# A change to a kernel

A Trainium2 kernel in Tile for eight cores. Each change is traced through the code before it is run; then its result is given, and at the end why.

## The inputs

From the reference program:

~~~python
kernel_name = 'mk_vit_tower_postln_d1_tok_img768_r4_9994be'
~~~

The reference program's inputs, by name, type and shape, before any split over the cores:

~~~text
x: bfloat16 [64, 3, 128, 128]
L0_tok_patch_w: bfloat16 [192, 3, 16, 16]
L0_tok_patch_b: bfloat16 [192]
L0_tok_ln_g: bfloat16 [192]
L0_tok_ln_b: bfloat16 [192]
L0_tok_qkv_w: bfloat16 [192, 576]
L0_tok_qkv_b: bfloat16 [576]
L0_tok_proj_w: bfloat16 [192, 192]
L0_tok_proj_b: bfloat16 [192]
L0_tok_ff1_w: bfloat16 [192, 768]
L0_tok_ff1_b: bfloat16 [768]
L0_tok_ff2_w: bfloat16 [768, 192]
L0_tok_ff2_b: bfloat16 [192]
L0_attn_W_qkv: bfloat16 [192, 576]
L0_attn_b_qkv: bfloat16 [576]
L0_attn_W_proj: bfloat16 [192, 192]
L0_attn_b_proj: bfloat16 [192]
L0_attn_W_gp: bfloat16 [192, 49]
L0_attn_alpha: bfloat16 [1]
L0_ffn_gate_w: bfloat16 [16, 192]
L0_ffn_w1: bfloat16 [16, 512, 192]
L0_ffn_w2: bfloat16 [16, 192, 512]
L0_ffn_w3: bfloat16 [16, 512, 192]
L0_ffn_sw1: bfloat16 [1024, 192]
L0_ffn_sw2: bfloat16 [192, 1024]
L0_ffn_sw3: bfloat16 [1024, 192]
~~~

## The kernel

This version passes the check below.

~~~python
from contextlib import ExitStack
import ml_dtypes
import numpy as np
import concourse.bass as bass
from concourse import mybir
from concourse.replica_groups import PhysicalAddress, get_dma_mask_from_physical, logical_to_physical_core_id
BF = mybir.dt.bfloat16
F16 = mybir.dt.float16
F32 = mybir.dt.float32
I32 = mybir.dt.int32
U32 = mybir.dt.uint32
ALU = mybir.AluOpType
ACT = mybir.ActivationFunctionType
AX = mybir.AxisListType
PE_ENG = mybir.EngineType.PE
SP_ENG = mybir.EngineType.SP
DVE_ENG = mybir.EngineType.DVE
ALL = ("core_a", "core_b", "hbm")
NE = 16
NOV = 15
NSLOT = 2048
ROW = 256
def input_shard_spec():
    return {
        "x": (ALL, None, None, None),
        "L0_ffn_w1": (ALL, None, None),
        "L0_ffn_w2": (ALL, None, None),
        "L0_ffn_w3": (ALL, None, None),
        "L0_ffn_sw1": (ALL, None),
        "L0_ffn_sw2": (None, ALL),
        "L0_ffn_sw3": (ALL, None),
    }
def _pe_table():
    n, d = 64, 192
    pos = np.arange(n, dtype=np.float32)[:, None]
    i = np.arange(d // 2, dtype=np.float32)[None, :]
    ang = pos / np.power(np.float32(10000.0), np.float32(2.0) * i / np.float32(d))
    pe = np.zeros((n, d), np.float32)
    pe[:, 0::2] = np.sin(ang)
    pe[:, 1::2] = np.cos(ang)
    return np.concatenate([pe, pe], 0)
def _consts():
    c = np.zeros((128, 128 * 4 + 6), np.float32)
    c[:, :128] = np.eye(128)
    blk = np.full((128, 128), -1e30, np.float32)
    blk[:64, :64] = 0
    blk[64:, 64:] = 0
    c[:, 128:256] = blk
    c[:, 256:384] = np.triu(np.ones((128, 128)), 1)
    c[:, 384:512] = 1.0
    for h in range(6):
        c[16 * h : 16 * h + 16, 512 + h] = 1.0
    return c.astype(ml_dtypes.bfloat16)
F_PE, F_THR, F_64E, F_CB, F_TOK, F_ONE, F_IB, F_I16, F_MH, F_EPS, F_HM = 0, 192, 199, 215, 231, 235, 252, 492, 508, 510, 511
F_N = 517
def _fconsts():
    c = np.zeros((128, F_N), np.float32)
    c[:, F_PE : F_PE + 192] = _pe_table()
    c[:, F_THR : F_THR + 7] = 64.0 * np.arange(1, 8)
    c[:, F_64E : F_64E + 16] = 64.0 * np.arange(16)
    c[:, F_CB : F_CB + 16] = 960.0 - 64.0 * np.arange(16)
    c[:, F_TOK : F_TOK + 4] = np.arange(4)[None] * 128 + np.arange(128)[:, None]
    c[:, F_ONE : F_ONE + 17] = 1.0
    c[:, F_IB : F_IB + 240] = np.repeat(np.arange(15), 16)[None]
    c[:, F_I16 : F_I16 + 16] = np.arange(16)[None]
    c[:, F_MH : F_MH + 2] = 0.5
    c[:, F_EPS] = 1e-5
    for h in range(6):
        c[16 * h : 16 * h + 16, F_HM + h] = 1.0
    return c
def kernel(tc, ins, outs):
    nc = tc.nc
    out = outs[0]
    x_in = ins["x"]
    g = lambda n: ins["L0_" + n][:]
    V, S, P, T = nc.vector, nc.scalar, nc.gpsimd, nc.tensor
    c_dram = nc.inline_tensor(_consts(), name="k_consts")
    f_dram = nc.inline_tensor(_fconsts(), name="k_fconsts")
    R4 = range(4)
    R2 = range(2)
    TS = [slice(t * 128, (t + 1) * 128) for t in R4]
    HS = [slice(h * 256, (h + 1) * 256) for h in R2]
    with ExitStack() as es:
        cst = es.enter_context(tc.sbuf_pool(name="cst", bufs=1))
        wk = es.enter_context(tc.sbuf_pool(name="wk", bufs=4))
        w3 = es.enter_context(tc.sbuf_pool(name="w3", bufs=3))
        sm = es.enter_context(tc.sbuf_pool(name="sm", bufs=4))
        L = es.enter_context(tc.sbuf_pool(name="L", bufs=1))
        dram = es.enter_context(tc.tile_pool(name="dr", bufs=1, space=bass.MemoryType.DRAM))
        ptr = es.enter_context(tc.psum_pool(name="ptr", bufs=2))
        pmm = es.enter_context(tc.psum_pool(name="pmm", bufs=6))
        def tr_ps():
            return ptr.tile([128, 1024], BF, name="trps", tag="trps")
        def mm_ps():
            return pmm.tile([128, 512], F32, name="mmps", tag="mmps")
        def act_set(name):
            tc.keep_in_program_order(S.preload_act_table_set(name))
        NLEXP = "natural_log_exp_and_others"
        GELU = "gelu_apprx_tanh_and_others"
        SILU = "silu_and_others"
        xin = L.tile([128, 3, 1024], BF, name="xin", tag="A")
        def load_x(b, eng):
            eng.dma_start(out=xin[16 * b : 16 * b + 16], in_=x_in[b].rearrange("c (hp pp) q -> hp c (pp q)", pp=8))
        cs = cst.tile([128, 518], BF, name="cs")
        pw = L.tile([96, 2, 768], BF, name="pw", tag="pw")
        fc = cst.tile([128, F_N], F32, name="fc")
        load_x(0, nc.sync)
        load_x(6, nc.gpsimd)
        load_x(1, nc.scalar)
        load_x(2, nc.sync)
        load_x(7, nc.gpsimd)
        load_x(3, nc.scalar)
        load_x(4, nc.sync)
        load_x(5, nc.scalar)
        nc.sync.dma_start(out=pw[:], in_=g("tok_patch_w").rearrange("(s d) c p q -> d s (c p q)", s=2))
        nc.scalar.dma_start(out=cs[:], in_=c_dram[:, :])
        ident, blkmask, tri, ones = (cs[:, i * 128 : (i + 1) * 128] for i in range(4))
        id96 = ident[0:96, 0:96]
        w13n = L.tile([128, 2, 2, 4, 192], BF, name="w13n", tag="nat")
        w2n = L.tile([96, 2, 2, 512], BF, name="w2n", tag="Z")
        xa = L.tile([128, 2816], BF, name="xa", tag="r2")
        xb_ = L.tile([128, 2816], BF, name="xb_", tag="r3")
        s1n, s3n = xa[:, 2048:2240], xa[:, 2240:2432]
        s2n = xa[0:96, 2432:2688].rearrange("p (s i) -> p s i", s=2)
        nc.sync.dma_start(out=w13n[:, 0], in_=g("ffn_w1").rearrange("e (p k) d -> p e (k d)", p=128))
        nc.sync.dma_start(out=w13n[:, 1], in_=g("ffn_w3").rearrange("e (p k) d -> p e (k d)", p=128))
        nc.sync.dma_start(out=s1n, in_=g("ffn_sw1")[:, :])
        nc.sync.dma_start(out=s3n, in_=g("ffn_sw3")[:, :])
        nc.sync.dma_start(out=s2n, in_=g("ffn_sw2").rearrange("(s d) i -> d s i", s=2))
        nc.sync.dma_start(out=fc[:], in_=f_dram[:, :])
        nc.sync.dma_start(out=w2n[:], in_=g("ffn_w2").rearrange("e (s d) i -> d e s i", s=2))
        wA = L.tile([96, 2, 1408], BF, name="wA", tag="r0")
        wB = L.tile([96, 2, 1408], BF, name="wB", tag="r1")
        f1w, qkvw = wA[:, :, 0:768], wA[:, :, 768:1344]
        aqkvw, apw, pjw, gpw = wB[:, :, 0:576], wB[:, :, 576:768], wB[:, :, 768:960], wB[:, :, 960:1009]
        f2w = cst.tile([128, 6, 192], BF, name="f2w")
        gwn = cst.tile([16, 192], BF, name="gwn")
        nc.sync.dma_start(out=f1w, in_=g("tok_ff1_w").rearrange("(s d) f -> d s f", s=2))
        nc.sync.dma_start(out=f2w[:], in_=g("tok_ff2_w").rearrange("(p k) d -> p k d", p=128))
        nc.sync.dma_start(out=qkvw, in_=g("tok_qkv_w").rearrange("(s d) f -> d s f", s=2))
        nc.sync.dma_start(out=pjw, in_=g("tok_proj_w").rearrange("(s d) f -> d s f", s=2))
        nc.sync.dma_start(out=aqkvw, in_=g("attn_W_qkv").rearrange("(s d) f -> d s f", s=2))
        nc.sync.dma_start(out=apw, in_=g("attn_W_proj").rearrange("(s d) f -> d s f", s=2))
        nc.sync.dma_start(out=gpw, in_=g("attn_W_gp").rearrange("(s d) f -> d s f", s=2))
        nc.sync.dma_start(out=gwn[:], in_=g("ffn_gate_w")[:, :])
        def bcast(name, ap, n=192):
            t = cst.tile([128, n], BF, name=name)
            nc.gpsimd.dma_start(out=t[:], in_=ap.partition_broadcast(128))
            return t
        def colvec(name, ap, p, k, pat="(k p) -> p k"):
            t = cst.tile([p, k], BF, name=name)
            with nc.allow_non_contiguous_dma(reason="small bias"):
                nc.gpsimd.dma_start(out=t[:], in_=ap.rearrange(pat, p=p))
            return t
        pb_bc = bcast("pb_bc", g("tok_patch_b"))
        lg_bc = bcast("lg_bc", g("tok_ln_g"))
        lb_bc = bcast("lb_bc", g("tok_ln_b"))
        alpha = cst.tile([128, 1], BF, name="alpha")
        nc.gpsimd.dma_start(out=alpha[:], in_=g("attn_alpha").partition_broadcast(128))
        f1b = colvec("f1b", g("tok_ff1_b"), 128, 6, "(p k) -> p k")
        f2b = colvec("f2b", g("tok_ff2_b"), 96, 2)
        qkvb = colvec("qkvb", g("tok_qkv_b"), 96, 6)
        pjb = colvec("pjb", g("tok_proj_b"), 96, 2)
        aqkvb = colvec("aqkvb", g("attn_b_qkv"), 96, 6)
        apb_bc = bcast("apb_bc", g("attn_b_proj"))
        peb = cst.tile([128, 192], F32, name="peb")
        P.tensor_tensor(out=peb[:], in0=fc[:, F_PE : F_PE + 192], in1=lb_bc[:], op=ALU.add)
        io512 = cst.tile([128, 512], F16, name="io512")
        P.iota(out=io512[:], pattern=[[1, 4], [4, 128]], base=0, channel_multiplier=0, allow_small_or_imprecise_dtypes=True)
        gwt = [cst.tile([128, 128], BF, name=f"gwp{i}") for i in R4]
        for t in R4:
            P.memset(gwt[t][:], 0.0)
        xslot = dram.tile([NSLOT, ROW // 2], F32, name="xslot")
        mhalf = cst.tile([128, 2], F32, name="mhalf")
        P.memset(mhalf[:], -0.5)
        zrow = cst.tile([128, ROW // 2], F32, name="zrow")
        P.memset(zrow[:], 0.0)
        P.memset(zrow[:, 96:97], -1.0)
        xsv = xslot[:, :].rearrange("(j p) c -> p j c", p=128)
        act_set(NLEXP)
        eps = fc[:, F_EPS : F_EPS + 1]
        def rstd(rs, var):
            S.activation(out=rs, in_=var, func=ACT.Ln, bias=eps)
            S.activation(out=rs, in_=rs, func=ACT.Exp, scale=-0.5)
        pwT = L.tile([128, 6, 192], BF, name="pwT", tag="pwT")
        xr = L.tile([128, 3, 8, 8, 16], BF, name="xr", tag="B")
        xT = [xa[:, 0:1024], xa[:, 1024:2048], xb_[:, 0:1024]]
        xT = [a.rearrange("p (h n w) -> p h n w", h=2, w=8) for a in xT]
        for j0 in range(0, 6, 3):
            ps = pmm.tile([128, 1024], BF, name="pps", tag="mmps")
            for j in range(3):
                for s in range(2):
                    T.transpose(out=ps[:, j * 192 + s * 96 : j * 192 + s * 96 + 96],
                                in_=pw[:, s, (j0 + j) * 128 : (j0 + j + 1) * 128], identity=id96)
            V.tensor_copy(out=pwT[:, j0 : j0 + 3, :], in_=ps[:, 0:576].rearrange("p (j d) -> p j d", j=3))
        for c in range(3):
            xs_ = xin[:, c].rearrange("p (pp w q) -> p w pp q", pp=8, w=8)
            V.tensor_copy(out=xr[:, c, 0:5], in_=xs_[:, 0:5])
            S.copy(out=xr[:, c, 5:8], in_=xs_[:, 5:8])
            for hw, en in ((0, V), (1, S)):
                ps = tr_ps() if hw == 0 else pmm.tile([128, 1024], BF, name="xps", tag="mmps")
                for w in range(4):
                    T.transpose(out=ps[:, w * 128 : (w + 1) * 128], in_=xr[:, c, hw * 4 + w].rearrange("p a b -> p (a b)"), identity=ident)
                o = xT[c][:, :, :, hw * 4 : hw * 4 + 4]
                i = ps[:, 0:512].rearrange("p (w bh ph) -> p ph bh w", w=4, ph=2)
                if hw == 0:
                    V.tensor_copy(out=o, in_=i)
                else:
                    S.copy(out=o, in_=i)
        x0T = L.tile([96, 2, 512], BF, name="x0T", tag="X")
        def to_T(dst, src_bf, t, on_act=False):
            ps = tr_ps()
            for s in range(2):
                T.transpose(out=ps[0:96, s * 128 : (s + 1) * 128], in_=src_bf[:, s * 96 : (s + 1) * 96], identity=ident)
            o, i = dst[:, :, TS[t]], ps[0:96, 0:256].rearrange("p (s n) -> p s n", s=2)
            if on_act:
                S.copy(out=o, in_=i)
            else:
                V.tensor_copy(out=o, in_=i)
        def stats(srcs, rs, pool=False):
            mv = sm.tile([128, 2, 2], F32, name="mv")
            sts = []
            for a in srcs:
                sts.append(sm.tile([128, 6], F32, name="st"))
                V.bn_stats(out=sts[-1][:], in_=a)
            for i, st in enumerate(sts):
                V.bn_aggr(out=mv[:, i], in_=st[:])
            if pool:
                ve = sm.tile([128, 2], F32, name="ve")
                V.tensor_scalar(out=ve[:], in0=mv[:, :, 1], scalar1=1e-5, scalar2=None, op0=ALU.add)
                P.tensor_tensor(out=rs[:], in0=ve[:], in1=mhalf[:], op=ALU.pow)
            else:
                rstd(rs[:], mv[:, :, 1])
            return mv
        ea = cst.tile([128, 1], F32, name="ea")
        sa = cst.tile([128, 2], F32, name="sa")
        sq = cst.tile([128, 2], F32, name="sq")
        for h in R2:
            pss = []
            for t in (2 * h, 2 * h + 1):
                ps = mm_ps()
                pss.append(ps)
                T.matmul(ps[:, 0:192], lhsT=ident, rhs=pb_bc[:], start=True, stop=False)
                for j in range(6):
                    c, ph = divmod(j, 2)
                    T.matmul(ps[:, 0:192], lhsT=xT[c][:, ph].rearrange("p n w -> p (n w)")[:, TS[t]],
                             rhs=pwT[:, j, :], start=False, stop=j == 5)
            rs = sm.tile([128, 2], F32, name="rs")
            mv = stats([p[:, 0:192] for p in pss], rs)
            if h == 0:
                tc.keep_in_program_order(S.activation(out=ea[:], in_=alpha[:], func=ACT.Exp, scale=-1.0))
            else:
                act_set(GELU)
            for i in R2:
                t = 2 * h + i
                xe = w3.tile([128, 192], F32, name="xe", tag="sub")
                x0b = wk.tile([128, 192], BF, name="x0b", tag="b192")
                V.scalar_tensor_tensor(out=xe[:], in0=pss[i][:, 0:192], scalar=mv[:, i, 0:1], in1=lg_bc[:], op0=ALU.subtract, op1=ALU.mult)
                V.scalar_tensor_tensor(out=x0b[:], in0=xe[:], scalar=rs[:, i : i + 1], in1=peb[:], op0=ALU.mult, op1=ALU.add)
                to_T(x0T, x0b[:], t, on_act=True)
        w13loc = L.tile([128, 2, 2, 768], BF, name="w13loc", tag="xsT")
        w2loc = L.tile([128, 2, 4, 192], BF, name="w2loc")
        wsl = L.tile([128, 704], BF, name="wsl", tag="pwT")
        ws13loc, ws2loc = wsl[0:96, 0:512], wsl[:, 512:704]
        def moe_shared():
            ps = tr_ps()
            for s in range(2):
                for m, wn in enumerate((s1n, s3n)):
                    T.transpose(out=ps[0:96, (s * 2 + m) * 128 : (s * 2 + m + 1) * 128], in_=wn[:, s * 96 : (s + 1) * 96], identity=ident)
                T.transpose(out=ps[:, 512 + s * 96 : 512 + s * 96 + 96], in_=s2n[:, s, :], identity=id96)
            V.tensor_copy(out=ws13loc, in_=ps[0:96, 0:512])
            V.tensor_copy(out=ws2loc, in_=ps[:, 512:704])
        def moe_weights(e):
            for m in range(2):
                ps = tr_ps()
                for k in range(4):
                    T.transpose(out=ps[:, k * 128 : (k + 1) * 128], in_=w13n[:, m, e, k, 0:128], identity=ident)
                for k in range(4):
                    T.transpose(out=ps[k % 2 * 64 : k % 2 * 64 + 64, 512 + k // 2 * 128 : 640 + k // 2 * 128], in_=w13n[:, m, e, k, 128:192], identity=ident)
                V.tensor_copy(out=w13loc[:, e, m], in_=ps[:, 0:768])
            ps = tr_ps()
            for k in range(4):
                for s in range(2):
                    T.transpose(out=ps[:, k * 192 + s * 96 : k * 192 + s * 96 + 96],
                                in_=w2n[:, e, s, k:512:4], identity=id96)
            V.tensor_copy(out=w2loc[:, e], in_=ps[:, 0:768].rearrange("p (k d) -> p k d", k=4))
        w13 = cst.tile([128, 8, 3072], BF, name="w13")
        w2 = cst.tile([128, 8, 1536], BF, name="w2")
        ws13 = cst.tile([96, 8, 512], BF, name="ws13")
        ws2 = cst.tile([128, 8, 192], BF, name="ws2")
        grp = [list(range(8))]
        def moe_broadcast(e):
            pairs = [(w13[:, :, e * 1536 : (e + 1) * 1536], w13loc[:, e].rearrange("p m i -> p (m i)")),
                     (w2[:, :, e * 768 : (e + 1) * 768], w2loc[:, e].rearrange("p k d -> p (k d)"))]
            if e == 0:
                pairs = [(ws13[:], ws13loc), (ws2[:], ws2loc)] + pairs
            with tc.collective(replica_groups=grp, shared_outs=[a for a, _ in pairs], sems=len(pairs)) as cc:
                for (dst, src), sem in zip(pairs, cc.sems):
                    cc.remote_dma_broadcast_einops(dst, src, remote_sem=sem, repeat="R p f -> S p R f")
                for (dst, src), sem in zip(pairs, cc.sems):
                    cc.wait_inc(sem, 16, acquire=[dst])
        w13f = w13[:].rearrange("p r f -> p (r f)")
        w2f = w2[:].rearrange("p r f -> p (r f)")
        hT = L.tile([128, 6, 512], BF, name="hT", tag="A")
        def ff1(srcT, h):
            for m in range(6):
                ps = mm_ps()
                for s in range(2):
                    T.matmul(ps[:, 0:256], lhsT=f1w[:, s, m:768:6], rhs=srcT[:, s, HS[h]], start=s == 0, stop=s == 1)
                S.activation(out=hT[:, m, HS[h]], in_=ps[:, 0:256], func=ACT.Gelu_apprx_tanh, bias=f1b[:, m : m + 1])
        def evacT(dst, pss, bias, h, eng="VS"):
            for s in R2:
                if eng[s] == "V":
                    V.tensor_scalar(out=dst[:, s, HS[h]], in0=pss[s][0:96, 0:256], scalar1=bias[:, s : s + 1], scalar2=None, op0=ALU.add)
                else:
                    S.activation(out=dst[:, s, HS[h]], in_=pss[s][0:96, 0:256], func=ACT.Identity, bias=bias[:, s : s + 1])
        def ff2(dst, h, res=None, eng="VS"):
            pss = [mm_ps() for s in R2]
            for s in range(2):
                o = pss[s][0:96, 0:256]
                if res is not None:
                    T.matmul(o, lhsT=id96, rhs=res[:, s, HS[h]], start=True, stop=False)
                for m in range(6):
                    T.matmul(o, lhsT=f2w[:, m, s * 96 : (s + 1) * 96], rhs=hT[:, m, HS[h]], start=m == 0 and res is None, stop=m == 5)
            evacT(dst, pss, f2b, h, eng)
        ff1(x0T, 0)
        ff1(x0T, 1)
        moe_shared()
        moe_weights(0)
        moe_broadcast(0)
        act_set(NLEXP)
        yo = L.tile([96, 2, 2, 512], BF, name="yo", tag="r3")
        y1T, oT = yo[:, 0], yo[:, 1]
        for h in R2:
            ff2(y1T, h)
        qk = L.tile([96, 2, 2, 512], BF, name="qk", tag="r2")
        qT, kT = qk[:, 0], qk[:, 1]
        kblk = L.tile([96, 2, 6, 512], BF, name="kblk", tag="B")
        vblk = L.tile([128, 8, 6, 2, 17], BF, name="vblk", tag="pw")
        P.memset(vblk[:], 0.0)
        P.memset(vblk[0:64, :, :, 0, 16:17], 1.0)
        P.memset(vblk[64:128, :, :, 1, 16:17], 1.0)
        KENG = "VVVVPS"
        def qkp(h):
            for s in range(2):
                pk, pq = mm_ps(), mm_ps()
                for k in range(2):
                    T.matmul(pk[0:96, 0:256], lhsT=qkvw[:, k, 192 + s * 96 : 288 + s * 96], rhs=y1T[:, k, HS[h]], start=k == 0, stop=k == 1)
                if h == 0:
                    V.tensor_scalar(out=kT[:, s, HS[h]], in0=pk[0:96, 0:256], scalar1=qkvb[:, 2 + s : 3 + s], scalar2=None, op0=ALU.add)
                else:
                    S.activation(out=kT[:, s, HS[h]], in_=pk[0:96, 0:256], func=ACT.Identity, bias=qkvb[:, 2 + s : 3 + s])
                for k in range(2):
                    T.matmul(pq[0:96, 0:256], lhsT=qkvw[:, k, s * 96 : s * 96 + 96], rhs=y1T[:, k, HS[h]], start=k == 0, stop=k == 1)
                S.activation(out=qT[:, s, HS[h]], in_=pq[0:96, 0:256], func=ACT.Identity, bias=qkvb[:, s : s + 1])
        def kbl(h):
            for s in range(2):
                for c, en in enumerate(KENG):
                    o, i, m = kblk[:, s, c, HS[h]], kT[:, s, HS[h]], fc[0:96, F_HM + c : F_HM + c + 1]
                    if en == "S":
                        S.activation(out=o, in_=i, func=ACT.Copy, scale=m)
                    else:
                        (V if en == "V" else P).tensor_scalar(out=o, in0=i, scalar1=m, scalar2=None, op0=ALU.mult)
        e_bf = [wk.tile([128, 12, 64], BF, name="e_bf") for t in R4]
        exps = []
        def scores(t):
            for s in R2:
                ps = mm_ps()
                for i in range(2):
                    b = 2 * t + i
                    T.matmul(ps[i * 64 : i * 64 + 64, 0:384], lhsT=qT[:, s, b * 64 : (b + 1) * 64], rhs=kblk[:, s, :, b * 64 : (b + 1) * 64], start=True, stop=True)
                mx = sm.tile([128, 6], F32, name="mx")
                sv = ps[:, 0:384].rearrange("p (h k) -> p h k", h=6)
                V.reduce_max(out=mx[:], in_=sv, axis=AX.X)
                sub = w3.tile([128, 6, 64], F32, name="sub")
                V.tensor_tensor(out=sub[:], in0=sv, in1=mx[:].unsqueeze(2).to_broadcast([128, 6, 64]), op=ALU.subtract)
                exps.append(S.activation(out=e_bf[t][:, s * 6 : (s + 1) * 6, :], in_=sub[:], func=ACT.Exp, scale=0.25))
        def vproj(bp):
            ps = mm_ps()
            for hp in range(2):
                for i in range(2):
                    b = bp * 2 + i
                    for k in range(2):
                        T.matmul(ps[hp * 64 : hp * 64 + 64, i * 96 : (i + 1) * 96], lhsT=y1T[:, k, b * 64 : (b + 1) * 64],
                                 rhs=qkvw[:, k, 384:576].rearrange("p (h two d) -> p h two d", two=2, d=16)[:, :, hp, :], start=k == 0, stop=k == 1)
            for hp in range(2):
                sl = slice(hp * 64, hp * 64 + 64)
                S.copy(out=vblk[sl, bp * 2 : bp * 2 + 2, :, hp, 0:16], in_=ps[sl, 0:192].rearrange("p (i h d) -> p i h d", i=2, d=16))
        pT, obs = {}, {}
        def avT(t):
            ps = tr_ps()
            for hp in range(6):
                T.transpose(out=ps[:, hp * 128 : (hp + 1) * 128], in_=e_bf[t][:, 2 * hp : 2 * hp + 2, :].rearrange("p a k -> p (a k)"), identity=ident)
            pT[t] = w3.tile([128, 6, 128], BF, name="pT")
            S.copy(out=pT[t][:], in_=ps[:, 0:768].rearrange("p (h q) -> p h q", h=6))
        def avM(t):
            po = mm_ps()
            for i in range(2):
                for hp in range(6):
                    T.matmul(po[i * 64 : i * 64 + 64, hp * 34 : (hp + 1) * 34], lhsT=pT[t][:, hp, i * 64 : (i + 1) * 64],
                             rhs=vblk[:, 2 * t + i, hp, :, :].rearrange("p a d -> p (a d)"), start=True, stop=True)
            pov = po[:, 0:204].rearrange("p (h d) -> p h d", d=17)
            ri = sm.tile([128, 12, 1], F32, name="ri")
            V.reciprocal(out=ri[:], in_=pov[:, :, 16:17])
            obs[t] = wk.tile([128, 192], BF, name="ob", tag="b192")
            V.tensor_tensor(out=obs[t][:].rearrange("p (h d) -> p h d", d=16), in0=pov[:, :, 0:16], in1=ri[:].to_broadcast([128, 12, 16]), op=ALU.mult)
        def avO(t):
            to_T(oT, obs[t][:], t, on_act=t < 2)
        x1T = L.tile([96, 2, 512], BF, name="x1T", tag="X1")
        def proj(h, eng):
            pss = [mm_ps() for s in R2]
            for s in range(2):
                o = pss[s][0:96, 0:256]
                T.matmul(o, lhsT=id96, rhs=x0T[:, s, HS[h]], start=True, stop=False)
                for k in range(2):
                    T.matmul(o, lhsT=pjw[:, k, s * 96 : (s + 1) * 96], rhs=oT[:, k, HS[h]], start=False, stop=k == 1)
            evacT(x1T, pss, pjbv, h, eng)
        H1o = L.tile([96, 2, 2, 512], BF, name="H1o", tag="r3")
        H1T = H1o[:, 0]
        qkp(0)
        qkp(1)
        kbl(0)
        scores(0)
        kbl(1)
        vproj(0)
        scores(1)
        vproj(1)
        pjbv = cst.tile([96, 2], F32, name="pjbv")
        ps = mm_ps()
        for s in range(2):
            for k in range(2):
                T.matmul(ps[0:96, s : s + 1], lhsT=pjw[:, k, s * 96 : (s + 1) * 96], rhs=qkvb[:, 4 + k : 5 + k], start=k == 0, stop=k == 1)
        V.tensor_tensor(out=pjbv[:], in0=ps[0:96, 0:2], in1=pjb[:], op=ALU.add)
        V.tensor_scalar_add(out=ea[:], in0=ea[:], scalar1=1.0)
        V.reciprocal(out=sa[:, 0:1], in_=ea[:])
        V.tensor_scalar(out=sa[:, 1:2], in0=sa[:, 0:1], scalar1=-1.0, scalar2=1.0, op0=ALU.mult, op1=ALU.add)
        P.tensor_tensor(out=sq[:], in0=sa[:], in1=fc[:, F_MH : F_MH + 2], op=ALU.pow)
        for t in R4:
            P.tensor_copy(out=gwt[t][:, 49:50], in_=sq[:, 0:1])
        avT(0)
        scores(2)
        avM(0)
        avT(1)
        vproj(2)
        vproj(3)
        avO(0)
        scores(3)
        pre = S.preload_act_table_set(GELU)
        tc.keep_in_program_order(pre)
        for d in exps:
            tc.add_manual_dep(pre.ins, d.ins.name, mybir.DependencyInfo(mybir.DependencyClass.NoSync, mybir.DependencyReason.DATA), reason="exponentials first")
        avM(1)
        avT(2)
        avO(1)
        avM(2)
        proj(0, "VS")
        avT(3)
        avO(2)
        avM(3)
        avO(3)
        proj(1, "VV")
        ff1(x1T, 0)
        ff1(x1T, 1)
        act_set(NLEXP)
        ff2(H1T, 0, res=x1T, eng="VV")
        ht = L.tile([128, 4, 2, 2, 128], BF, name="ht", tag="Z")
        scale2 = 192 ** -0.5
        qk2 = L.tile([96, 2, 2, 512], BF, name="qk2", tag="r2")
        q2T, k2T = qk2[:, 0], qk2[:, 1]
        H2T = L.tile([96, 2, 512], BF, name="H2T", tag="X")
        rowf = L.tile([128, 2, 4, ROW // 2], F32, name="rowf", tag="nat")
        rowt = rowf[:].bitcast(BF)
        P.memset(rowf[:, :, :, 98:128], 0.0)
        for k in range(2):
            P.tensor_copy(out=rowf[:, k, :, 96], in_=fc[:, F_TOK : F_TOK + 4])
        def qk2proj(h):
            for s in range(2):
                pq, pk = mm_ps(), mm_ps()
                for k in range(2):
                    T.matmul(pq[0:96, 0:256], lhsT=aqkvw[:, k, s * 96 : s * 96 + 96], rhs=H1T[:, k, HS[h]], start=k == 0, stop=k == 1)
                S.activation(out=q2T[:, s, HS[h]], in_=pq[0:96, 0:256], func=ACT.Identity, bias=aqkvb[:, s : s + 1])
                for k in range(2):
                    T.matmul(pk[0:96, 0:256], lhsT=aqkvw[:, k, 192 + s * 96 : 288 + s * 96], rhs=H1T[:, k, HS[h]], start=k == 0, stop=k == 1)
                V.tensor_scalar(out=k2T[:, s, HS[h]], in0=pk[0:96, 0:256], scalar1=aqkvb[:, 2 + s : 3 + s], scalar2=scale2, op0=ALU.add, op1=ALU.mult)
        v2a = L.tile([128, 2, 2, 192], BF, name="v2a", tag="X1")
        e2, v2, egs, rsm, gps, hps, wbs, pggs = {}, {}, {}, {}, {}, {}, {}, {}
        def g1a(h):
            pgp, psc = gps[h] = mm_ps(), mm_ps()
            for i in R2:
                t = 2 * h + i
                for k in range(2):
                    T.matmul(pgp[:, i * 64 : i * 64 + 49], lhsT=q2T[:, k, TS[t]], rhs=gpw[:, k, :], start=k == 0, stop=k == 1)
            for i in R2:
                t = 2 * h + i
                o = psc[:, i * 128 : 128 + i * 128]
                T.matmul(o, lhsT=ident, rhs=blkmask, start=True, stop=False)
                for k in range(2):
                    T.matmul(o, lhsT=q2T[:, k, TS[t]], rhs=k2T[:, k, TS[t]], start=False, stop=k == 1)
        def g1b(h):
            pgp, psc = gps[h]
            nm = sm.tile([128, 2, 2], F32, name="nm")
            pgp = pgp[:, 0:128].rearrange("p (i e) -> p i e", i=2)[:, :, 0:49]
            V.reduce_max(out=nm[:, 0], in_=pgp, axis=AX.X, negate=True)
            V.reduce_max(out=nm[:, 1], in_=psc[:, 0:256].rearrange("p (i e) -> p i e", i=2), axis=AX.X, negate=True)
            egs[h] = w3.tile([128, 2, 49], F32, name="eg")
            e2[h] = w3.tile([128, 2, 128], F32, name="e2", tag="sub")
            su = sm.tile([128, 2, 2], F32, name="su")
            for i in R2:
                S.activation(out=egs[h][:, i], in_=pgp[:, i], func=ACT.Exp, bias=nm[:, 0, i : i + 1], accum_out=su[:, 0, i : i + 1])
            for i in R2:
                S.activation(out=e2[h][:, i], in_=psc[:, i * 128 : 128 + i * 128], func=ACT.Exp, bias=nm[:, 1, i : i + 1], accum_out=su[:, 1, i : i + 1])
            rsm[h] = sm.tile([128, 2, 2], F32, name="rsm")
            for a in R2:
                V.reciprocal(out=rsm[h][:, a], in_=su[:, a])
                if a == 0:
                    for i in R2:
                        V.tensor_scalar(out=gwt[2 * h + i][:, 0:49], in0=egs[h][:, i], scalar1=rsm[h][:, 0, i : i + 1], scalar2=sq[:, 1:2], op0=ALU.mult, op1=ALU.mult)
        def gv(h):
            pv = mm_ps()
            for i in R2:
                for k in range(2):
                    T.matmul(pv[:, i * 192 : (i + 1) * 192], lhsT=H1T[:, k, TS[2 * h + i]], rhs=wvp[:, k, :], start=k == 0, stop=k == 1)
            v2[h] = v2a[:, h]
            V.tensor_tensor(out=v2[h], in0=pv[:, 0:384].rearrange("p (i d) -> p i d", i=2), in1=bvp[:].unsqueeze(1).to_broadcast([128, 2, 192]), op=ALU.add)
        def gh(h):
            for i in R2:
                ph = hps[2 * h + i] = mm_ps()
                T.matmul(ph[:, 0:192], lhsT=ident, rhs=apb_bc[:], start=True, stop=False)
                for k in range(2):
                    T.matmul(ph[:, k * 96 : (k + 1) * 96], lhsT=H1T[:, k, TS[2 * h + i]], rhs=id96, start=False, stop=False)
        def g2a(h):
            pt = tr_ps()
            for i in R2:
                T.transpose(out=pt[:, i * 128 : (i + 1) * 128], in_=gwt[2 * h + i][:], identity=ident)
            gwT = w3.tile([128, 2, 128], BF, name="gwT", tag="pT")
            S.copy(out=gwT[:], in_=pt[:, 0:256].rearrange("p (i n) -> p i n", i=2))
            pgg = pggs[h] = mm_ps()
            for i in R2:
                T.matmul(pgg[:, i * 128 : (i + 1) * 128], lhsT=gwT[:, i], rhs=gwT[:, i], start=True, stop=True)
        def g2b(h):
            wbs[h] = wk.tile([128, 2, 128], BF, name="wb", tag="e_bf")
            for i in R2:
                V.scalar_tensor_tensor(out=wbs[h][:, i], in0=e2[h][:, i], scalar=rsm[h][:, 1, i : i + 1], in1=pggs[h][:, i * 128 : (i + 1) * 128], op0=ALU.mult, op1=ALU.mult)
            pt = tr_ps()
            for i in R2:
                T.transpose(out=pt[:, i * 128 : (i + 1) * 128], in_=wbs[h][:, i], identity=ident)
            wT = wk.tile([128, 2, 128], BF, name="wT", tag="e_bf")
            V.tensor_copy(out=wT[:], in_=pt[:, 0:256].rearrange("p (i n) -> p i n", i=2))
            for i in R2:
                T.matmul(hps[2 * h + i][:, 0:192], lhsT=wT[:, i], rhs=v2[h][:, i], start=False, stop=True)
        def norm_a(a0, a1, pool=False):
            rs = sm.tile([128, 2], F32, name="rs")
            mv = stats([a0, a1], rs, pool)
            return rs, mv
        def norm_b(o0, o1, a0, a1, rs, mv):
            nb = sm.tile([128, 1], F32, name="nb")
            V.tensor_scalar(out=nb[:], in0=mv[:, 1, 0:1], scalar1=rs[:, 1:2], scalar2=-1.0, op0=ALU.mult, op1=ALU.mult)
            S.activation(out=o1, in_=a1, func=ACT.Identity, scale=rs[:, 1:2], bias=nb[:])
            V.tensor_scalar(out=o0, in0=a0, scalar1=mv[:, 0, 0:1], scalar2=rs[:, 0:1], op0=ALU.subtract, op1=ALU.mult)
        mx8 = cst.tile([128, 4, 8], F32, name="mx8")
        i8 = cst.tile([128, 4, 8], U32, name="i8")
        rsh = {}
        def lna(h):
            rsh[h] = norm_a(hps[2 * h][:, 0:192], hps[2 * h + 1][:, 0:192])
        def lnh(h):
            t = 2 * h
            a = hps[t][:, 0:192], hps[t + 1][:, 0:192]
            norm_b(rowt[:, 0, t, 0:192], rowt[:, 0, t + 1, 0:192], *a, *rsh[h])
            pt = tr_ps()
            for i in R2:
                for s in range(2):
                    T.transpose(out=pt[0:96, s * 256 + i * 128 : s * 256 + (i + 1) * 128], in_=rowt[:, 0, t + i, s * 96 : (s + 1) * 96], identity=ident)
            V.tensor_copy(out=H2T[:, :, HS[h]], in_=pt[0:96, 0:512].rearrange("p (s n) -> p s n", s=2))
            P.tensor_copy(out=rowt[:, 1, t : t + 2, 0:192], in_=rowt[:, 0, t : t + 2, 0:192])
            pg = mm_ps()
            for i in R2:
                for k in range(2):
                    T.matmul(pg[:, i * 16 : (i + 1) * 16], lhsT=H2T[:, k, TS[t + i]], rhs=gT[:, k, :], start=k == 0, stop=k == 1)
            pgs[h] = pg
            for i in R2:
                V.max(out=mx8[:, t + i], in_=pg[:, i * 16 : (i + 1) * 16])
            for i in R2:
                V.max_index(out=i8[:, t + i], in_max=mx8[:, t + i], in_values=pg[:, i * 16 : (i + 1) * 16])
        pgs = {}
        qk2proj(0)
        g1a(0)
        moe_weights(1)
        moe_broadcast(1)
        ff2(H1T, 1, res=x1T)
        wvT = cst.tile([96, 2, 192], BF, name="wvT")
        wvp = cst.tile([96, 2, 192], BF, name="wvp")
        bvp = cst.tile([128, 192], F32, name="bvp")
        pt = tr_ps()
        for k in range(2):
            for s in range(2):
                T.transpose(out=pt[0:96, s * 192 + k * 96 : s * 192 + k * 96 + 96], in_=aqkvw[:, k, 384 + s * 96 : 480 + s * 96], identity=id96)
        V.tensor_copy(out=wvT[:], in_=pt[0:96, 0:384].rearrange("p (s d) -> p s d", s=2))
        ps = mm_ps()
        for k in range(2):
            for s in range(2):
                T.matmul(ps[0:96, k * 192 : (k + 1) * 192], lhsT=wvT[:, s, k * 96 : (k + 1) * 96], rhs=apw[:, s, :], start=s == 0, stop=s == 1)
        V.tensor_copy(out=wvp[:], in_=ps[0:96, 0:384].rearrange("p (k d) -> p k d", k=2))
        ps = mm_ps()
        for s in range(2):
            T.matmul(ps[:, 0:192], lhsT=aqkvb[:, 4 + s : 5 + s].to_broadcast([96, 128]), rhs=apw[:, s, :], start=s == 0, stop=s == 1)
        V.tensor_copy(out=bvp[:], in_=ps[:, 0:192])
        gT = cst.tile([96, 2, 16], BF, name="gT")
        pt = tr_ps()
        for s in range(2):
            T.transpose(out=pt[0:96, s * 16 : (s + 1) * 16], in_=gwn[:, s * 96 : (s + 1) * 96], identity=ident[0:16, 0:16])
        V.tensor_copy(out=gT[:], in_=pt[0:96, 0:32].rearrange("p (s e) -> p s e", s=2))
        g1b(0)
        qk2proj(1)
        g2a(0)
        g1a(1)
        gv(0)
        g1b(1)
        gh(0)
        g2b(0)
        gv(1)
        g2a(1)
        gh(1)
        g2b(1)
        lna(0)
        lnh(0)
        lna(1)
        lnh(1)
        es.enter_context(tc.manual_schedule(engines={PE_ENG, DVE_ENG}))
        oh = cst.tile([128, 2, 4, 16], F32, name="oh")
        i16 = fc[:, F_I16 : F_I16 + 16]
        for k in range(2):
            V.tensor_tensor(out=oh[:, k], in0=i16.unsqueeze(1).to_broadcast([128, 4, 16]),
                            in1=i8[:, :, k].unsqueeze(2).to_broadcast([128, 4, 16]), op=ALU.is_equal)
        msk = cst.tile([128, 4, 16], BF, name="msk")
        V.tensor_tensor(out=msk[:], in0=oh[:, 0], in1=oh[:, 1], op=ALU.add)
        pp = mm_ps()
        mskf = msk[:].rearrange("p t e -> p (t e)")
        T.matmul(pp[:, 0:64], lhsT=tri, rhs=mskf, start=True, stop=False, skip_group_check=True)
        for t in R4:
            T.matmul(pp[:, 16 * (t + 1) : 80], lhsT=ones, rhs=msk[:, t].unsqueeze(1).to_broadcast([128, 4 - t, 16]),
                     start=False, stop=t == 3, skip_group_check=True)
        ex = cst.tile([128, 4, 17], F32, name="ex")
        es_ = sm.tile([128, 4], F32, name="es_")
        for h in R2:
            V.tensor_tensor(out=ex[:, 2 * h : 2 * h + 2, 0:16], in0=pgs[h][:, 0:32].rearrange("p (t e) -> p t e", t=2),
                            in1=mx8[:, 2 * h : 2 * h + 2, 0:1].to_broadcast([128, 2, 16]), op=ALU.subtract)
        V.tensor_tensor(out=ex[:, :, 16], in0=mx8[:, :, 1], in1=mx8[:, :, 0], op=ALU.subtract)
        S.activation(out=ex[:], in_=ex[:], func=ACT.Exp)
        tmp = wk.tile([128, 16, 7], F32, name="tmp", tag="e_bf")
        nov = cst.tile([128, 17], F32, name="nov")
        P.memset(nov[:, 0:1], 0.0)
        ovi = cst.tile([128, 17], F32, name="ovi")
        bb = cst.tile([128, 16], F32, name="bb")
        sl_ = cst.tile([128, 4, 16], F32, name="sl_")
        ps2 = cst.tile([128, 4, 16], F32, name="ps2")
        slf = sm.tile([128, 8], F32, name="slf")
        slu = cst.tile([128, 8], U32, name="slu")
        ppv = pp[:, 0:64].rearrange("p (t e) -> p t e", t=4)
        V.tensor_tensor(out=tmp[:], in0=pp[:, 64:80].unsqueeze(2).to_broadcast([128, 16, 7]),
                        in1=fc[:, F_THR : F_THR + 7].unsqueeze(1).to_broadcast([128, 16, 7]), op=ALU.is_gt)
        V.tensor_tensor(out=ps2[:], in0=ppv, in1=fc[:, F_64E : F_64E + 16].unsqueeze(1).to_broadcast([128, 4, 16]), op=ALU.add)
        V.reduce_sum(out=nov[:, 1:17], in_=tmp[:], axis=AX.X)
        V.reduce_sum(out=es_[:], in_=ex[:, :, 0:16], axis=AX.X)
        V.tensor_tensor_scan(out=ovi[:], data0=fc[:, F_ONE : F_ONE + 17], data1=nov[:], initial=0.0, op0=ALU.mult, op1=ALU.add)
        V.reciprocal(out=rowf[:, 0, :, 97], in_=es_[:])
        V.scalar_tensor_tensor(out=bb[:], in0=ovi[:, 0:16], scalar=64.0, in1=fc[:, F_CB : F_CB + 16], op0=ALU.mult, op1=ALU.add)
        V.tensor_tensor(out=rowf[:, 1, :, 97], in0=ex[:, :, 16], in1=rowf[:, 0, :, 97], op=ALU.mult)
        V.scalar_tensor_tensor(out=sl_[:], in0=ppv, scalar=64.0, in1=bb[:].unsqueeze(1).to_broadcast([128, 4, 16]), op0=ALU.is_ge, op1=ALU.mult)
        V.tensor_tensor(out=sl_[:], in0=sl_[:], in1=ps2[:], op=ALU.add)
        V.tensor_tensor(out=oh[:].rearrange("p k t e -> p k (t e)"), in0=oh[:].rearrange("p k t e -> p k (t e)"),
                        in1=sl_[:].rearrange("p t e -> p (t e)").unsqueeze(1).to_broadcast([128, 2, 64]), op=ALU.mult)
        V.reduce_sum(out=slf[:], in_=oh[:].rearrange("p k t e -> p (k t) e"), axis=AX.X)
        V.tensor_copy(out=slu[:], in_=slf[:])
        ebt = w3.tile([1, 15, 16], F32, name="ebt", tag="sub")
        V.tensor_tensor(out=ebt[:], in0=ovi[0:1, 1:17].unsqueeze(1).to_broadcast([1, 15, 16]),
                        in1=fc[0:1, F_IB : F_IB + 240].rearrange("p (b e) -> p b e", b=15), op=ALU.is_le)
        eb = cst.tile([1, 15], F32, name="eb")
        V.reduce_sum(out=eb[:], in_=ebt[:], axis=AX.X)
        offs = cst.tile([1, 15], I32, name="offs")
        V.tensor_scalar(out=offs[:], in0=eb[:], scalar1=15.0, scalar2=None, op0=ALU.min)
        novi = cst.tile([1, 1], I32, name="novi")
        V.tensor_scalar(out=novi[:], in0=ovi[0:1, 16:17], scalar1=15.0, scalar2=None, op0=ALU.min)
        act_set(SILU)
        nc.sync.dma_start(out=xsv, in_=zrow[:].unsqueeze(1).to_broadcast([128, 16, ROW // 2]))
        scat = []
        for i in range(8):
            k, t = divmod(i, 4)
            d = P.indirect_dma_start(out=xslot[:, :], out_offset=bass.IndirectOffsetOnAxis(ap=slu[:, i : i + 1], axis=0),
                                     in_=rowf[:, k, t, :], in_offset=None)
            for o in scat:
                tc.declare_no_dep(d.ins, o.ins, reason="slots are distinct")
            scat.append(d)
        xs = L.tile([128, 16, ROW // 2], F32, name="xs", tag="A")
        def xread(qt, eng):
            rd = eng.dma_start(out=xs[:, qt * 4 : qt * 4 + 4], in_=xsv[:, qt * 4 : qt * 4 + 4])
            for o in scat:
                tc.add_manual_dep(rd.ins, o.ins.name, mybir.DependencyInfo(mybir.DependencyClass.Sync, mybir.DependencyReason.DATA), reason="slot rows")
            return rd
        def behind(d, o):
            tc.add_manual_dep(d.ins, o.ins.name, mybir.DependencyInfo(mybir.DependencyClass.Sync, mybir.DependencyReason.DATA), reason="order of the loads")
        xread(0, nc.scalar)
        rd2 = xread(2, nc.scalar)
        every = cst.tile([128, 2, 8, 384], BF, name="every")
        P.memset(every[:], 0.0)
        ring = {}
        NR = 6
        RT = ["r0", "r1", "r2", "r3", "nat", "B"]
        def fetch(b, after=None):
            if b >= NOV:
                return
            e = nc.values_load(offs[0:1, b : b + 1], engines=[SP_ENG], min_val=0, max_val=15)
            r = L.tile([128, 2304], BF, name="ring", tag=RT[b % NR])
            d = nc.sync.dma_start(out=r[:, 0:1536], in_=w13f[:, bass.ds(e * 1536, 1536)])
            d2 = nc.sync.dma_start(out=r[:, 1536:2304], in_=w2f[:, bass.ds(e * 768, 768)])
            if after is not None:
                behind(d, after)
                behind(d2, after)
            ring[b] = r
        for b in range(5):
            fetch(b, rd2 if b >= 2 else None)
            if b == 3:
                behind(xread(1, nc.sync), rd2)
                behind(xread(3, nc.sync), rd2)
        yacc = [mm_ps() for _ in range(2)]
        def yv(t):
            return yacc[t // 2][:, (t % 2) * 192 : (t % 2) * 192 + 192]
        for t in R4:
            for s in R2:
                T.matmul(yv(t)[:, s * 96 : (s + 1) * 96], lhsT=H2T[:, s, t:512:4], rhs=id96, start=t % 2 == 0 and s == 0, stop=False, skip_group_check=True)
        hs = L.tile([128, 8, 512], BF, name="hs", tag="B")
        for k in range(8):
            p1 = mm_ps()
            p3 = mm_ps()
            for m, p in ((0, p1), (1, p3)):
                for s in range(2):
                    T.matmul(p[:], lhsT=ws13[:, k, (s * 2 + m) * 128 : (s * 2 + m + 1) * 128], rhs=H2T[:, s, :], start=s == 0, stop=s == 1)
            sl = wk.tile([128, 512], BF, name="sl", tag="e_bf")
            S.activation(out=sl[:], in_=p1[:], func=ACT.Silu)
            V.tensor_tensor(out=hs[:, k], in0=p3[:], in1=sl[:], op=ALU.mult)
        def shared_down(ks):
            for k in ks:
                for t in R4:
                    T.matmul(yv(t), lhsT=hs[:, k, t:512:4], rhs=ws2[:, k, :], start=False, stop=False, skip_group_check=True)
        shared_down(range(6))
        xsT = L.tile([128, 2, NSLOT], BF, name="xsT", tag="xsT")
        xsb = xs[:].bitcast(BF)
        def xst(j0):
            ps = tr_ps()
            for i in R2:
                for r in R2:
                    T.transpose(out=ps[r * 64 : r * 64 + 64, 256 + i * 128 : 384 + i * 128], in_=xsb[:, j0 + i, 128:192], identity=ident)
            for i in R2:
                T.transpose(out=ps[:, i * 128 : (i + 1) * 128], in_=xsb[:, j0 + i, 0:128], identity=ident)
            S.copy(out=xsT[:, :, j0 * 128 : (j0 + 2) * 128], in_=ps[:, 0:512].rearrange("p (s n) -> p s n", s=2))
        order = [0, 8, 1, 2, 9, 3, 10, 4, 11, 5, 12, 6, 7, 13, 14, 15]
        NMAIN = 13
        NDYN = 10
        def blocks(j):
            return [b for b in (2 * j, 2 * j + 1) if b < 31]
        state = {}
        def wup(b, m, o, rows=slice(0, 128)):
            o += m * 768
            return w13f[rows, b * 1536 + o : b * 1536 + o + 128] if b < 16 else ring[b - 16][rows, o : o + 128]
        def up(qs):
            phs = {q: [mm_ps(), mm_ps()] for q in qs}
            def dst(q, m, k, h):
                o = m * 256 + k // 2 * 128 + h * 64
                return phs[q][k % 2][:, o : o + 64]
            for q in qs:
                for h, b in enumerate(blocks(order[q])):
                    for m in R2:
                        for k in R4:
                            T.matmul(dst(q, m, k, h), lhsT=wup(b, m, k * 128), rhs=xsT[:, 0, b * 64 : (b + 1) * 64],
                                     start=h == m == 0 and k < 2, stop=False, skip_group_check=True)
            for q in qs:
                nb = len(blocks(order[q]))
                for h, b in enumerate(blocks(order[q])):
                    for m in R2:
                        for k in R4:
                            rows = slice(k % 2 * 64, k % 2 * 64 + 64)
                            T.matmul(dst(q, m, k, h), lhsT=wup(b, m, 512 + k // 2 * 128, rows), rhs=xsT[rows, 1, b * 64 : (b + 1) * 64],
                                     start=False, stop=True, skip_group_check=True)
                for par in R2:
                    pv = phs[q][par][:].rearrange("p (m k n) -> p m k n", m=2, k=2)[:, :, :, 0 : 64 * nb]
                    sl = w3.tile([128, 2, 128], BF, name="slb", tag="sub")
                    S.activation(out=sl[:, :, 0 : 64 * nb], in_=pv[:, 0], func=ACT.Silu)
                    V.tensor_tensor(out=ht[:, q % 4, par, :, 0 : 64 * nb], in0=pv[:, 1], in1=sl[:, :, 0 : 64 * nb], op=ALU.mult)
        def perm(q):
            j = order[q]
            c = q % 6
            pt_ = w3.tile([128, 512], BF, name="pt_", tag="pT") if c < 3 else L.tile([128, 512], BF, name="pt_", tag=("pw", "w2loc", "X1")[c - 3])
            V.tensor_scalar(out=pt_[:], in0=io512[:], scalar1=xs[:, j, 96:97], scalar2=xs[:, j, 97:98], op0=ALU.is_equal, op1=ALU.mult)
            state[q] = [pt_]
        def down(qs):
            yps = ptr.tile([128, 512], F32, name="yps", tag="trps")
            for c, q in enumerate(qs):
                for k in range(4):
                    for h, b in enumerate(blocks(order[q])):
                        w = w2f[:, b * 768 + k * 192 : b * 768 + (k + 1) * 192] if b < 16 else ring[b - 16][:, 1536 + k * 192 : 1536 + (k + 1) * 192]
                        T.matmul(yps[h * 64 : h * 64 + 64, c * 192 : (c + 1) * 192], lhsT=ht[:, q % 4, k % 2, k // 2, h * 64 : h * 64 + 64], rhs=w,
                                 start=k == 0 and c == 0, stop=k == 3, skip_group_check=True)
            for q in qs:
                for b in blocks(order[q]):
                    if 16 <= b < 16 + NDYN - NR:
                        fetch(b - 16 + NR)
            ys = wk.tile([128, 2, 192], BF, name="ys", tag="b192")
            ns = [64 * len(blocks(order[q])) for q in qs]
            if ns == [128, 128]:
                S.copy(out=ys[:], in_=yps[:, 0:384].rearrange("p (c d) -> p c d", c=2))
            else:
                for c, n in enumerate(ns):
                    S.copy(out=ys[0:n, c], in_=yps[0:n, c * 192 : (c + 1) * 192])
            for c, q in enumerate(qs):
                state[q] += [ys, c, ns[c]]
        def back(q, ts=R4):
            pt_, ys, c, n = state[q]
            for t in ts:
                T.matmul(yv(t), lhsT=pt_[0:n, TS[t]], rhs=ys[0:n, c], start=False, stop=q in (NMAIN - 1, 15), skip_group_check=True)
        done = set()
        def need(q):
            j0 = order[min(q, 15)] // 2 * 2
            if j0 not in done:
                done.add(j0)
                xst(j0)
        need(0)
        shared_down((6,))
        need(1)
        shared_down((7,))
        fetch(5)
        cnt = nc.values_load(novi[0:1, 0:1], min_val=0, max_val=15)
        steps = [(0, 1), (2, 3), (4, 5), (6, 7), (8, 9), (10, 11), (12,)]
        def needs(i, c):
            if i < len(steps) and c < len(steps[i]):
                need(steps[i][c])
        def ups(qs):
            up(qs)
            for q in qs:
                perm(q)
        ups(steps[0])
        needs(1, 0)
        needs(1, 1)
        for i, qs in enumerate(steps):
            if i + 1 < len(steps):
                ups(steps[i + 1])
            down(qs)
            needs(i + 2, 0)
            if 1 <= i < len(steps) - 1:
                back(steps[i - 1][0])
            needs(i + 2, 1)
            if 1 <= i < len(steps) - 1:
                back(steps[i - 1][1])
        for h in R2:
            for q in steps[-2] + steps[-1]:
                back(q, (2 * h, 2 * h + 1))
        with tc.If(cnt > NDYN):
            for b in range(NDYN, NOV):
                fetch(b)
            need(13)
            ups((13, 14))
            need(15)
            down((13, 14))
            ups((15,))
            back(13)
            back(14)
            down((15,))
            back(15)
        res = L.tile([128, 2, 384], BF, name="res", tag="pwT")
        ov = out.rearrange("b n d -> (b n) d").rearrange("(r p t) d -> p r (t d)", r=8, t=4)
        with tc.collective(replica_groups=grp, shared_outs=[every[:, h] for h in R2], sems=2) as cc:
            ab = [(yv(2 * h), yv(2 * h + 1)) for h in R2]
            (rs0, mv0), (rs1, mv1) = [norm_a(*a, pool=True) for a in ab]
            nm = sm.tile([128, 2], F32, name="nmean")
            nb = sm.tile([128, 2], F32, name="nb2")
            V.tensor_scalar(out=nm[:], in0=mv1[:, :, 0], scalar1=-1.0, scalar2=None, op0=ALU.mult)
            for i in R2:
                V.tensor_scalar(out=res[:, 0, i * 192 : (i + 1) * 192], in0=ab[0][i], scalar1=mv0[:, i, 0:1], scalar2=rs0[:, i : i + 1], op0=ALU.subtract, op1=ALU.mult)
                S.activation(out=nb[:, i : i + 1], in_=nm[:, i : i + 1], func=ACT.Copy, scale=rs1[:, i : i + 1])
            for i in R2:
                S.activation(out=res[:, 1, i * 192 : (i + 1) * 192], in_=ab[1][i], func=ACT.Identity, scale=rs1[:, i : i + 1], bias=nb[:, i : i + 1])
            for arm in tc.SwitchCoreId([mybir.EngineType.Pool]):
                me = arm.logical % 8
                phys = [logical_to_physical_core_id(arm.logical - me + r, arm.node_id_4) for r in range(8)]
                root = PhysicalAddress.from_phys(phys[0], node_id=arm.node_id_4)
                for h in R2:
                    cc.remote_dma(every[:, h, me], res[:, h], remote_sem=cc.sems[h], pid=root.pnc, routing_id=root.rid,
                                  dma_engine_mask=get_dma_mask_from_physical(phys[me], phys[0]))
                if me == 0:
                    arrive = sum(get_dma_mask_from_physical(p, phys[0]).bit_count() for p in phys)
                    for h in R2:
                        cc.wait_inc(cc.sems[h], arrive, acquire=[every[:, h]])
        for h in R2:
            (nc.sync if h == 0 else nc.scalar).dma_start(out=ov[:, :, h * 384 : (h + 1) * 384], in_=every[:, h])
~~~

## The check

Each version is built for the chip and then run in the instruction-level simulator with its race detector on. The run must end, and the outputs must be finite and agree with the reference within bounds. A version can fail by a data race, a semaphore race, a deadlock, NaN or inf, wrong values, a read of memory that it has not written, or a refusal by the build. The simulator fills memory that was never written with NaN and refuses most reads of bytes that still belong to an earlier tile. Tile gives a tile its slot at its first write; tiles of one tag take their slots in the order in which the code first writes them, while other ready work may be reordered; a deadlock over slots is found when the kernel is built. The race detector takes semaphore waits and drains, with what follows from them, as order. Queue order serves between TensorE's matmuls and transposes, except in the row-tile case below; on another engine it does not order a compute instruction's write after an earlier compute instruction's read, whatever the distance. It also counts as data races, when nothing orders them, two engines on one PSUM bank and 32-partition quadrant, reads included; two matmuls from different row tiles of one tiling mode into one bank and quadrant; and two Pool instructions in which different Q7 cores both read or both write the same 16 partitions, the cores being counted from each operand's start partition. A wait on an engine's compute instruction covers its earlier compute instructions. Most reads of SBUF or PSUM bytes last written under another tensor's name are refused, padding included.

## Change 1, to the kernel above

~~~diff
--- before.py
+++ after.py
@@ -58,10 +58,10 @@
     c[:, F_PE : F_PE + 192] = _pe_table()
     c[:, F_THR : F_THR + 7] = 64.0 * np.arange(1, 8)
     c[:, F_64E : F_64E + 16] = 64.0 * np.arange(16)
-    c[:, F_CB : F_CB + 16] = 960.0 - 64.0 * np.arange(16)
+    c[:, F_CB : F_CB + 16] = 1280.0 - 64.0 * np.arange(16)
     c[:, F_TOK : F_TOK + 4] = np.arange(4)[None] * 128 + np.arange(128)[:, None]
     c[:, F_ONE : F_ONE + 17] = 1.0
-    c[:, F_IB : F_IB + 240] = np.repeat(np.arange(15), 16)[None]
+    c[:, F_IB : F_IB + 240] = np.repeat(np.arange(15) - 5, 16)[None]
     c[:, F_I16 : F_I16 + 16] = np.arange(16)[None]
     c[:, F_MH : F_MH + 2] = 0.5
     c[:, F_EPS] = 1e-5
@@ -852,12 +852,12 @@
         for h in R2:
             for q in steps[-2] + steps[-1]:
                 back(q, (2 * h, 2 * h + 1))
-        with tc.If(cnt > NDYN):
+        with tc.If(cnt > 5):
             for b in range(NDYN, NOV):
                 fetch(b)
             need(13)
+            need(14)
             ups((13, 14))
-            need(15)
             down((13, 14))
             ups((15,))
             back(13)
~~~

### Trace

1. The hunks.
- `F_CB` base goes from 960 to 1280: feeds `bb`, then `sl_`, `slu`, the scatter rows of `xslot`.
- `F_IB` goes from 0..14 to -5..9: feeds `ebt`, `eb`, `offs`, the expert fetched into each `ring` tile.
- `tc.If(cnt > NDYN)` becomes `tc.If(cnt > 5)`.
- `need(14)` is added before `ups((13, 14))`, and `need(15)` is removed: `xst`, tag `trps`, `xsT` columns.

2. Slot arithmetic. For position p in expert e, the slot is p + 64e, plus `bb` = 64·ovi[e] + 1280 − 64e when p ≥ 64. An overflowing token gets p + 1280 + 64·ovi. At p = 64, ovi = 0 this is 1344, block 21; before it was 1024, block 16. The i-th overflow block is now 21+i. The constants are exact in fp32.

3. Does `ring` agree? `ebt` counts experts with ovi[e+1] ≤ b−5. For b = 0..4 the right side is negative, so `eb` = 0 and expert 0 is loaded. For b = 5 the count is of ovi ≤ 0, the expert owning overflow 0, which is block 16+5 = 21. For b = 14 it is overflow 9, block 30. Past the last overflow the count is 16, clipped to 15, where `w13f` still has columns. Agreement holds.

4. Blocks 16..20 hold only `zrow`: zeros, index −1, weight 0. The products are 0 and `perm` matches no token. No NaN enters.

5. Main loop coverage: `order[0:13]` holds j = 0..12, blocks 0..25, overflows 0..4. The branch holds 13, 14, 15, blocks 26..30, overflows 5..9. Threshold 5 is the right boundary.

6. Can `cnt` exceed 10? Overflow 10 would be block 31, which `blocks` drops, and overflow 11 would scatter to row 2048 or beyond. The count is a property of the inputs. In the old version, `cnt > 10` entered a branch where `need(13)` is a no-op (j0 = 12, done for order 12), and `ups((13, 14))` then read `xsT` of j = 14 before `need(15)` wrote it. Those bytes would be unwritten or an earlier tile's, so that version would have failed. It passes, so every core has `cnt` ≤ 10. The highest slot is below 31·64 = 1984.

7. The branch now probably runs: 1024 assignments over 16 experts average 64, so about half overflow. Its contents need the care of new code. `need(13)`: j0 = 12, nothing. `need(14)`: j0 = 14, `xst(14)` writes `xsT` columns 1792..2047, from `xs` j = 14, 15 read by `xread(3)`. `ups((13, 14))` then reads blocks 26..29, and `ups((15,))` reads block 30, all written. Removing `need(15)` loses nothing.

8. Ring slots. `fetch(10..14)` take tags nat, B, r0, r1, r2, last held by ring 4..8, whose readers (blocks 20..24) finish in `down` of the main steps. Waits point backwards only. `down((13, 14))` refetches only for b below 20, so nothing there.

9. PSUM slots. `yacc` holds 2 of 6 `mmps`; `ups((13, 14))` takes 4, and `ups((15,))` takes 2 after `V`/`S` read them. `trps` has 2 bufs, each freed by an `S.copy`. No cycle. `perm(13)`, `perm(14)` use pT, whose earlier readers are `back` calls before the branch; `perm(15)`, c = 3, uses pw, last held by q = 9.

10. Half block q = 15: nb = 1, and `Silu` and the multiply read only columns 0..63. `down` starts with k = 0, c = 0 and writes partitions 0..63; `ys[0:64, 0]` is copied. `back(15)` contracts `pt_[0:64]` with `ys[0:64]`, both starting at partition 0.

11. Is `back(15)` a row-tile race on `yacc`? All its matmuls use row tile 0, so no two different row tiles of one mode meet there. In `up`, rows 0..63 and 64..127 go to `phs[q][k%2]`, separate banks.

12. Earlier `stop=True` at q = 12: the Trainium skill says on its PSUM page that `last_mm` has no observable effect and that a matmul without `first_mm` adds where the bit is set. `yv` keeps accumulating correctly.

13. The final statistics read `yv` after the branch, on cores that take it and cores that skip it; Tile generates those waits. `ht` slots q%4 = 1, 2, 3 are likewise tracked, as slices of one tile.

14. Forecast: a pass. The riskiest new access is the now executed read of `xsT` for blocks 28..30, closed by `need(14)` before `ups((13, 14))`. What remains is the first real execution of the branch.

Verdict before the run: it passes the check (chance of passing: 83 in 100).

### Result

The version passed the check.

## Why change 1 passed

A near version read memory that it had not written, or went out of bounds:

~~~text
concourse.bass_interp.WorkerFailure: Worker process crashed during simulation: 1 (exit code 1), 2 (exit code 1), 3 (exit code 1), 4 (exit code 1), 5 (exit code 1), 6 (exit code 1), 7 (exit code 1), 8 (exit code 1)
Worker 1 raised RuntimeError: Attempt to read data for sbuf tensor xsT_1434 (id: 174) accessed memory that's potentially conflicting with
- w13loc_343 (line 261, id: 58)
(The other workers' errors are in this exception's `raised`, and on stderr.)
~~~

From that version to this one:

~~~diff
--- before.py
+++ after.py
@@ -857,6 +857,6 @@
                 fetch(b)
             need(13)
+            need(14)
             ups((13, 14))
-            need(15)
             down((13, 14))
             ups((15,))
~~~

The most fragile place is the tail branch, `tc.If(cnt > 5)`. Moving overflow blocks to 21 and up makes blocks 26..30, `order` entries 13, 14 and 15, carry tokens once `cnt` passes 5.

There, `ups((13, 14))` reads `xsT` columns for j = 13 and j = 14. `need(13)` gives `j0 = 12`, which the main steps already put in `done`, so it emits nothing. Only `need(14)` reaches `xst(14)`, which writes columns 1792..2047 before `up` reads columns 1792..1919; block 30 then reads 1920..1983.

The near version has `need(15)` after `ups((13, 14))`. That also gives `j0 = 14`, but one line too late. The first read of those columns then met bytes last written as `w13loc`, which shares tag `xsT`. The message names exactly that pair, `xsT_1434` and `w13loc_343`, and on all eight workers a crash is reported.

The lowered threshold matches the renumbering: the main loop covers blocks up to 25, overflows 0..4. `F_CB` and `F_IB` shift by the same five blocks, since 1280 − 960 = 320 = 5·64, so slots and fetched experts agree. The rule, that most reads of another tile's bytes are refused, comes from the check and the message.

On a chip. No chip run of this version is shown, and a pass in the simulator leaves that open.

The trace in hindsight. The forecast was right. Step 7 decided it: `need(14)` writes the columns before `ups((13, 14))`. Step 6 correctly derived how the late `need(15)` would fail, which the near version's message confirms.

Step 9 holds, "last held by q = 9" for tag pw included. `c = q % 6` equals 3 at q = 3, 9 and 15, so q = 9 is the last before 15; it also holds that "`perm(13)`, `perm(14)` use pT, whose earlier readers are `back` calls": 13 % 6 = 1 and 14 % 6 = 2 do use pT, and its three buffers were last taken by q = 7, 8 and 12, all with `back` before the branch. 

Step 7's "probably runs" was a guess; the near version's crash settles that the branch ran.

To carry over. When a block renumbering or a lowered threshold makes a rarely taken branch run, trace each lazily produced tile range in it and check that its producer is emitted before the first reader, allowing for helpers that skip pairs already done.
